# A change to a kernel

A Trainium2 kernel in raw Bass. Each change is traced through the code before it is run; then its result is given, and at the end why.

## The kernel

This version passes the check below.

~~~python
from contextlib import ExitStack
import concourse.bass as bass
from concourse import mybir
F32 = mybir.dt.float32
F32R = mybir.dt.float32r
I32 = mybir.dt.int32
U32 = mybir.dt.uint32
ALU = mybir.AluOpType
ACT = mybir.ActivationFunctionType
P = 128
QUAD = 4
GROUP = 4
EARLY = (3, 5, 6)
WARMING = 10
RAW = 3
TABLES = 3
RING = 12
ACT_CHUNKS = (1, 1)
def table_split(rows):
    n = next(n for n in range(P, 0, -1) if rows % n == 0)
    return n, rows // n
def dlrm_tower(nc, dense, ids, ids_by_table, gathered_tables, picked_tables, table_of_slot,
               w1z, w1d, w2, b2, w3, out):
    B, D = dense.shape
    NG, NK = len(gathered_tables), len(picked_tables)
    NF = 1 + NG + NK
    NM = NF - 1
    T = B // P
    TQ = P // QUAD
    QROW = QUAD * NM
    BANK_QUADS = 512 // QROW
    GJOBS = TQ // BANK_QUADS
    MM = (NM + 3) // 4
    H1, H2 = w2.shape
    C1 = H1 // P
    slots = [list(range(g, min(g + GROUP, 1 + NG))) for g in range(0, 1 + NG, GROUP)]
    TG = len(slots)
    splits = [table_split(tb.shape[0]) for tb in picked_tables]
    KP, CMAX = max(n for n, _ in splits), max(c for _, c in splits)
    W = 32
    with ExitStack() as ctx:
        def sb(name, shape, dt=F32):
            return ctx.enter_context(nc.sbuf_tensor(name, shape, dt))
        def psum(name, shape):
            return ctx.enter_context(nc.psum_tensor(name, shape, F32))
        def sem(name):
            return ctx.enter_context(nc.semaphore(name))
        ids_sb = sb("ids_sb", [P, T, ids.shape[1]], I32)
        rows = sb("rows", [P, 2, 1 + NG, D])
        feat = sb("feat", [P, T, P, W])
        ident = sb("ident", [P, P])
        warm = sb("warm", [P, P])
        w1z_sb = sb("w1z_sb", [P, MM, H1])
        w1z_hi = sb("w1z_hi", [P, MM, H1], F32R)
        w1d_sb = sb("w1d_sb", [P, H1])
        w2_sb = sb("w2_sb", [P, C1, H2])
        b2_sb = sb("b2_sb", [P, H2])
        w3_sb = sb("w3_sb", [P, H2])
        h1 = sb("h1", [P, H1])
        h1t = sb("h1t", [P, C1, P])
        h2 = sb("h2", [P, H2])
        h2w = sb("h2w", [P, H2])
        y = sb("y", [P, T])
        row_ids_int = sb("row_ids_int", [P, CMAX], I32)
        row_ids = {c: sb(f"row_ids_{c}", [P, c]) for c in sorted({c for _, c in splits})}
        with ExitStack() as of_picks:
            def pick_sb(name, shape, dt=F32):
                return of_picks.enter_context(nc.sbuf_tensor(name, shape, dt))
            ids_bc = pick_sb("ids_bc", [P, RAW, B], I32)
            distance = pick_sb("distance", [P, B])
            table = pick_sb("table", [P, RAW, CMAX * D])
            table_hi = pick_sb("table_hi", [P, TABLES, CMAX * D], F32R)
            table_lo = pick_sb("table_lo", [P, TABLES, CMAX * D], F32R)
            onehot = pick_sb("onehot", [P, RING, B], F32R)
        w1z_lo = sb("w1z_lo", [P, MM, H1], F32R)
        gram_hi = sb("gram_hi", [P, TQ, QROW], F32R)
        gram_lo = sb("gram_lo", [P, TQ, QROW], F32R)
        z_hi = sb("z_hi", [P, MM, P], F32R)
        z_lo = sb("z_lo", [P, MM, P], F32R)
        ps_t = psum("ps_t", [P, 2, GROUP * P])
        ps_g = psum("ps_g", [P, 3, 512])
        ps_h1 = psum("ps_h1", [P, H1])
        ps_h1t = psum("ps_h1t", [P, C1, P])
        ps_h2 = psum("ps_h2", [P, 512])
        ids_in = sem("ids_in")
        ids_bc_in = [sem(f"ids_bc_in_{n}") for n in range(RAW)]
        dense_in = [sem(f"dense_in_{n}") for n in range(2)]
        table_in = [sem(f"table_in_{n}") for n in range(RAW)]
        w1z_in = [sem(f"w1z_in_{n}") for n in range(2)]
        first_half_in = sem("first_half_in")
        w1d_in = sem("w1d_in")
        w2_in = sem("w2_in")
        gathered = [[sem(f"gathered_{t}_{g}") for g in range(TG)] for t in range(T)]
        ident_zeroed = sem("ident_zeroed")
        ident_ready = sem("ident_ready")
        pads_zeroed = sem("pads_zeroed")
        z_filled = sem("z_filled")
        w1_hi_ready = sem("w1_hi_ready")
        w1_lo_ready = sem("w1_lo_ready")
        ids_made = sem("ids_made")
        row_ids_ready = sem("row_ids_ready")
        warm_ready = sem("warm_ready")
        hi_ready = sem("hi_ready")
        lo_ready = sem("lo_ready")
        first_hi_ready = sem("first_hi_ready")
        first_lo_ready = sem("first_lo_ready")
        onehot_ready = [sem(f"onehot_ready_{n}") for n in range(2)]
        distance_ready = sem("distance_ready")
        onehot_used = sem("onehot_used")
        picked_taken = sem("picked_taken")
        transposed = sem("transposed")
        turned = [sem(f"turned_{n}") for n in range(2)]
        products = sem("products")
        products_hi = sem("products_hi")
        products_taken = sem("products_taken")
        z_hi_ready = [sem(f"z_hi_ready_{n}") for n in range(2)]
        z_lo_ready = [sem(f"z_lo_ready_{n}") for n in range(2)]
        l1_done = sem("l1_done")
        h1_ready = sem("h1_ready")
        h1_transposed = sem("h1_transposed")
        h1t_ready = sem("h1t_ready")
        l2_done = sem("l2_done")
        h2_sum = sem("h2_sum")
        h2_ready = sem("h2_ready")
        y_ready = sem("y_ready")
        out_done = sem("out_done")
        def chunk(k, i):
            return sum(c for _, c in splits[:k]) + i
        def wait_picked(eng, k):
            eng.wait_ge(onehot_used, chunk(k, splits[k][1]))
        def wait_chunk_free(eng, k, i):
            if chunk(k, i) >= RING:
                eng.wait_ge(onehot_used, chunk(k, i) - RING + 1)
        def chunks_until(k, i, who):
            act_from = splits[k][1] - ACT_CHUNKS[k % 2]
            before = sum(splits[j][1] - ACT_CHUNKS[j % 2] if who == 0 else ACT_CHUNKS[j % 2] for j in range(k))
            return before + (min(i + 1, act_from) if who == 0 else max(0, i + 1 - act_from))
        def table_cols(k):
            c = splits[k][1]
            return (slice(0, c // 2 * D), slice(c // 2 * D, c * D)) if k == 0 else (slice(0, c * D),)
        def table_loads(k):
            return sum(32 if splits[j][0] % 16 else 16 for j in range(k % RAW, k + 1, RAW))
        H = GJOBS // 2
        PAIRS_AFTER = {H: [(0, 0, H, (0, 1))], H + 1: [(0, 0, H, (2, 3))],
                       GJOBS - 1: [(0, H, H, (0, 1, 2, 3)), (1, 0, GJOBS, (0, 1, 2, 3))]}
        halves = (slice(0, MM // 2), slice(MM // 2, MM))
        block = ctx.enter_context(nc.Block())
        def steps(pick, turn, product, l1, turn_h1, l2, copies_turns=True):
            for k in range(NK):
                pick(k)
                if 0 < k <= TG:
                    turn(0, k - 1)
            for g in range(NK - 1, TG):
                turn(0, g)
            for t in range(T):
                for n in range(GJOBS):
                    product(t, n)
                    if n == 0 and t > 0:
                        turn_h1(t - 1)
                    if n in EARLY and t + 1 < T:
                        turn(t + 1, EARLY.index(n))
                if t > 0:
                    l2(t - 1)
                if t + 1 < T:
                    for g in range(len(EARLY), TG - 1):
                        turn(t + 1, g)
                l1(t)
                if t + 1 < T and copies_turns:
                    turn(t + 1, TG - 1)
            turn_h1(T - 1)
            l2(T - 1)
        def nothing(*_):
            pass
        @block.sync
        def _(sp):
            def load_ids(k):
                sp.dma_start(ids_bc[:, k % RAW, :], ids_by_table[k:k + 1, :].to_broadcast([P, B])).then_inc(ids_bc_in[k % RAW], 16)
            def load_table(k):
                n, c = splits[k]
                if k >= RAW:
                    for who in range(2):
                        sp.wait_ge(onehot_ready[who], chunks_until(k - RAW, splits[k - RAW][1] - 1, who))
                    sp.wait_ge(hi_ready, k - RAW + 1)
                    sp.wait_ge(lo_ready, k - RAW + 1)
                if k == 0:
                    load_ids(0)
                src = picked_tables[k].rearrange("(p c) d -> p (c d)", c=c)
                cut = n // 16 * 16
                for part, cols in enumerate(table_cols(k)):
                    loaded = first_half_in if k == 0 and part == 0 else table_in[k % RAW]
                    sp.dma_start(table[0:cut, k % RAW, cols], src[0:cut, cols]).then_inc(loaded, 16)
                    if cut < n:
                        sp.dma_start(table[cut:n, k % RAW, cols], src[cut:n, cols]).then_inc(loaded, 16)
                if k > 0:
                    load_ids(k)
            load_table(0)
            load_table(1)
            for t in range(2):
                sp.dma_start(rows[:, t, 0, :], dense[t * P:(t + 1) * P, :]).then_inc(dense_in[t], 16)
            for k in range(2, NK):
                if k in (3, 5):
                    n = k // 2 - 1
                    sp.dma_start(w1z_sb[:, halves[n], :], w1z[:, halves[n], :]).then_inc(w1z_in[n], 16)
                load_table(k)
            sp.dma_start(w1d_sb[:], w1d).then_inc(w1d_in, 16)
            sp.dma_start(w2_sb[:], w2.rearrange("(c p) h -> p c h", p=P)).then_inc(w2_in, 16)
            sp.dma_start(b2_sb[:], b2.to_broadcast([P, H2])).then_inc(w2_in, 16)
            sp.dma_start(w3_sb[:], w3.to_broadcast([P, H2])).then_inc(w2_in, 16)
            for t in range(2, T):
                sp.wait_ge(transposed, TG * (t - 2) + 1)
                sp.dma_start(rows[:, t % 2, 0, :], dense[t * P:(t + 1) * P, :]).then_inc(dense_in[t % 2], 16)
            for t in range(T):
                sp.wait_ge(y_ready, t + 1)
                sp.dma_start(out[t * P:(t + 1) * P, :], y[:, t:t + 1]).then_inc(out_done, 16)
            sp.wait_ge(out_done, 16 * T)
        @block.gpsimd
        def _(pool):
            for n, (c, tile) in enumerate(row_ids.items()):
                if n > 0:
                    pool.wait_ge(row_ids_ready, n)
                pool.iota(row_ids_int[:, 0:c], pattern=[[1, c]], base=0, channel_multiplier=c).then_inc(ids_made, 1)
                pool.wait_ge(ids_made, n + 1)
                pool.tensor_copy(tile[:], row_ids_int[:, 0:c]).then_inc(row_ids_ready, 1)
            pool.memset(feat[:, T // 2:T, :, NF:W], 0.0).then_inc(pads_zeroed, 1)
            pool.wait_ge(ids_in, 16)
            for t in range(T):
                for g, ss in enumerate(slots):
                    if t >= 2:
                        pool.wait_ge(transposed, TG * (t - 2) + g + 1)
                    for s in ss:
                        if s > 0:
                            i = table_of_slot[s]
                            pool.indirect_dma_start(
                                out=rows[:, t % 2, s, :], out_offset=None, in_=gathered_tables[s - 1],
                                in_offset=bass.IndirectOffsetOnAxis(ap=ids_sb[:, t, i:i + 1].bitcast(U32), axis=0),
                            ).then_inc(gathered[t][g], 16)
                    if t == 0 and g == 0:
                        pool.memset(ident[:], 0.0).then_inc(ident_zeroed, 1)
                        pool.wait_ge(ident_zeroed, 1)
                        pool.affine_select(out=ident[:], in_=ident[:], compare_op=ALU.not_equal, fill=1.0, base=0,
                                           pattern=[[-1, P]], channel_multiplier=1).then_inc(ident_ready, 1)
        def bank(job):
            return job % 3
        def wait_bank(eng, job):
            last = job - 3
            if last < 0:
                return
            if last < NK:
                eng.wait_ge(picked_taken, last + 1)
            else:
                eng.wait_ge(products_taken, last - NK + 1)
        def turner(n):
            return 1 if n < TG else (TG - 1 - n % TG) % 2
        def wait_turned(eng, n):
            eng.wait_ge(turned[turner(n)], len([i for i in range(n + 1) if turner(i) == turner(n)]))
        def turned_out(eng, copy, t, g, who):
            n, ss = t * TG + g, slots[g]
            if turner(n) == who:
                eng.wait_ge(transposed, n + 1)
                copy(feat[:, t, :, ss[0]:ss[-1] + 1].rearrange("p b f -> p f b"),
                     ps_t[:, n % 2, 0:len(ss) * P].rearrange("p (f b) -> p f b", b=P)).then_inc(turned[who], 1)
        @block.tensor
        def _(pe):
            pe.wait_ge(warm_ready, 1)
            for _ in range(WARMING):
                pe.matmul(ps_h1[:, 0:P], warm[:], warm[:], start=True, stop=True)
            def pick(k):
                n, c = splits[k]
                if k > 0:
                    pe.wait_ge(hi_ready, k + 1)
                wait_bank(pe, k)
                order = ([(i, 0) for i in range(c)] + [(i, 1) for i in range(c)] if k == 0 else
                         [(i, part) for i in range(c) for part in range(2)])
                for m, (i, part) in enumerate(order):
                    if k == 0 and i in (0, c // 2):
                        pe.wait_ge(((first_hi_ready, hi_ready), (first_lo_ready, lo_ready))[part][int(i > 0)], 1)
                    if part == 0:
                        who = int(i >= c - ACT_CHUNKS[k % 2])
                        pe.wait_ge(onehot_ready[who], chunks_until(k, i, who))
                    elif k > 0 and i == 0:
                        pe.wait_ge(lo_ready, k + 1)
                    mm = pe.matmul(ps_g[:, bank(k), :], (table_hi, table_lo)[part][0:n, k % TABLES, i * D:(i + 1) * D],
                                   onehot[0:n, chunk(k, i) % RING, :], start=(m == 0), stop=(m == 2 * c - 1))
                    if part == 1:
                        mm.then_inc(onehot_used, 1)
            def turn(t, g):
                n, ss = t * TG + g, slots[g]
                if n == 0:
                    pe.wait_ge(ident_ready, 1)
                if g == 0:
                    pe.wait_ge(dense_in[t % 2], 16 * (t // 2 + 1))
                pe.wait_ge(gathered[t][g], 16 * len([s for s in ss if s > 0]))
                if n >= 2:
                    wait_turned(pe, n - 2)
                for i, s in enumerate(ss):
                    last = pe.transpose(ps_t[:, n % 2, i * P:(i + 1) * P], rows[:, t % 2, s, :], ident[:])
                last.then_inc(transposed, 1)
            def product(t, n):
                if n == 0:
                    if t == 0:
                        pe.wait_ge(picked_taken, NK)
                        pe.wait_ge(pads_zeroed, 2)
                    wait_turned(pe, (t + 1) * TG - 1)
                    wait_turned(pe, (t + 1) * TG - 2)
                job = NK + t * GJOBS + n
                wait_bank(pe, job)
                for q in range(BANK_QUADS):
                    b = QUAD * (n * BANK_QUADS + q)
                    quad_all = feat[:, t, b:b + QUAD, :].rearrange("p b f -> p (b f)")
                    quad_used = feat[:, t, b:b + QUAD, 1:NF]
                    last = pe.matmul(ps_g[:, bank(job), q * QROW:(q + 1) * QROW], quad_all, quad_used,
                                     start=True, stop=True)
                last.then_inc(products, 1)
            def l1(t):
                if t == 0:
                    pe.wait_ge(w1d_in, 16)
                else:
                    pe.wait_ge(h1_ready, t)
                pe.matmul(ps_h1[:], feat[:, t, :, 0], w1d_sb[:], start=True, stop=False)
                if t == 0:
                    pe.wait_ge(w1_lo_ready, 2)
                for ready, z, weights in ((z_hi_ready, z_hi, (w1z_hi, w1z_lo)), (z_lo_ready, z_lo, (w1z_hi,))):
                    for n in range(2):
                        pe.wait_ge(ready[n], t + 1)
                    for mm in range(MM):
                        if z is z_lo and mm == MM // 2 and t + 1 < T:
                            turn(t + 1, TG - 1)
                        for w in weights:
                            last = pe.matmul(ps_h1[:], z[:, mm, :], w[:, mm, :], start=False,
                                             stop=(z is z_lo and mm == MM - 1))
                last.then_inc(l1_done, 1)
            def turn_h1(t):
                pe.wait_ge(h1_ready, t + 1)
                if t > 0:
                    pe.wait_ge(h1t_ready, t)
                for c in range(C1):
                    last = pe.transpose(ps_h1t[:, c, :], h1[:, c * P:(c + 1) * P], ident[:])
                last.then_inc(h1_transposed, 1)
            def l2(t):
                if t == 0:
                    pe.wait_ge(w2_in, 48)
                else:
                    pe.wait_ge(h2_sum, t)
                pe.wait_ge(h1t_ready, t + 1)
                for c in range(C1):
                    last = pe.matmul(ps_h2[:, 0:H2], h1t[:, c, :], w2_sb[:, c, :], start=(c == 0), stop=(c == C1 - 1))
                last.then_inc(l2_done, 1)
            steps(pick, turn, product, l1, turn_h1, l2, copies_turns=False)
        def bank_products(job):
            return ps_g[:, bank(NK + job), 0:BANK_QUADS * QROW].rearrange("p (q c) -> p q c", c=QROW)
        def pairs_out(eng, copy, t, n, who, parts_out=(0, 1)):
            for part, first_bank, banks, ss in PAIRS_AFTER.get(n, ()):
                if part not in parts_out:
                    continue
                gram, z, ready, there = ((gram_hi, z_hi, z_hi_ready, products_hi),
                                         (gram_lo, z_lo, z_lo_ready, products_taken))[part]
                if t > 0:
                    eng.wait_ge(l1_done, t)
                elif part == 0:
                    eng.wait_ge(z_filled, 3)
                eng.wait_ge(there, t * GJOBS + first_bank + banks)
                q0, q1 = first_bank * BANK_QUADS, (first_bank + banks) * BANK_QUADS
                for s in ss:
                    k = len(range(s, NM, 4))
                    for i in range(QUAD):
                        if (i + s) % 2 == who:
                            if t > 0:
                                parts = [(NF, 0, k)]
                            elif s == 0 and z is z_hi:
                                parts = [(NF, 0, 1), (W, 1, k)]
                            else:
                                parts = [(W, 0, k)]
                            for rows_out, m, end in parts:
                                src = gram[W * i:W * i + rows_out, q0:q1, i * NM:(i + 1) * NM]
                                src = src[:, :, s + 4 * m:min(NM, s + 4 * end):4]
                                dst = z[W * s:W * s + rows_out, m:end, QUAD * q0:QUAD * q1]
                                dst = dst.rearrange("p m (q i) -> p m q i", i=QUAD)[:, :, :, i]
                                last = copy(dst, src.rearrange("p q m -> p m q"))
                if first_bank + banks == GJOBS:
                    last.then_inc(ready[who], 1)
        @block.vector
        def _(dve):
            def pick(k):
                n, c = splits[k]
                if k == 0:
                    dve.memset(warm[:], 0.0).then_inc(warm_ready, 1)
                    dve.memset(feat[:, 0:T // 2, :, NF:W], 0.0).then_inc(pads_zeroed, 1)
                    dve.wait_ge(row_ids_ready, len(row_ids))
                dve.wait_ge(ids_bc_in[k % RAW], 16 * (k // RAW + 1))
                for i in range(c - ACT_CHUNKS[k % 2]):
                    wait_chunk_free(dve, k, i)
                    dve.tensor_scalar(onehot[0:n, chunk(k, i) % RING, :], ids_bc[0:n, k % RAW, :],
                                      row_ids[c][0:n, i:i + 1], None, ALU.is_equal).then_inc(onehot_ready[0], 1)
                    if i == (c - ACT_CHUNKS[k % 2] - 1 if k == 0 else 1):
                        if k >= TABLES:
                            wait_picked(dve, k - TABLES)
                        for part, cols in enumerate(table_cols(k)):
                            first = k == 0 and part == 0
                            dve.wait_ge(first_hi_ready if first else hi_ready, k + 1)
                            dve.tensor_tensor(table_lo[0:n, k % TABLES, cols], table[0:n, k % RAW, cols],
                                              table_hi[0:n, k % TABLES, cols].bitcast(F32),
                                              ALU.subtract).then_inc(first_lo_ready if first else lo_ready, 1)
            def turn(t, g):
                turned_out(dve, dve.tensor_copy, t, g, 0)
            def split_w1(n):
                dve.wait_ge(w1_hi_ready, n + 1)
                dve.tensor_tensor(w1z_lo[:, halves[n], :], w1z_sb[:, halves[n], :],
                                  w1z_hi[:, halves[n], :].bitcast(F32), ALU.subtract).then_inc(w1_lo_ready, 1)
            def product(t, n):
                if t == 0 and n == 0:
                    for who in range(2):
                        dve.wait_ge(onehot_ready[who], chunks_until(NK - 1, splits[-1][1] - 1, who))
                    dve.wait_ge(lo_ready, NK)
                    split_w1(0)
                    wait_picked(dve, NK - 1)
                    dve.memset(z_hi[0:W, 0, :].bitcast(F32), 1.0).then_inc(z_filled, 1)
                    for z in (z_hi, z_lo):
                        dve.memset(z[W * (NM % 4):P, MM - 1, :].bitcast(F32), 0.0).then_inc(z_filled, 1)
                    split_w1(1)
                job = t * GJOBS + n
                if t > 0:
                    for other in range(2):
                        dve.wait_ge(z_lo_ready[other], t)
                pairs_out(dve, dve.tensor_copy, t, n, 0, (0,))
                dve.wait_ge(products_hi, job + 1)
                dve.tensor_tensor(gram_lo[:, n * BANK_QUADS:(n + 1) * BANK_QUADS, :], bank_products(job),
                                  gram_hi[:, n * BANK_QUADS:(n + 1) * BANK_QUADS, :].bitcast(F32),
                                  ALU.subtract).then_inc(products_taken, 1)
                pairs_out(dve, dve.tensor_copy, t, n, 0, (1,))
            def l2(t):
                if t == 0:
                    dve.wait_ge(w2_in, 48)
                else:
                    dve.wait_ge(y_ready, t)
                dve.wait_ge(l2_done, t + 1)
                dve.tensor_tensor(h2[:], ps_h2[:, 0:H2], b2_sb[:], ALU.add).then_inc(h2_sum, 1)
                dve.wait_ge(h2_sum, t + 1)
                dve.scalar_tensor_tensor(out=h2w[:], in0=h2[:], scalar=0.0, in1=w3_sb[:], op0=ALU.max, op1=ALU.mult,
                                         accum_out=y[:, t:t + 1]).then_inc(y_ready, 1)
            steps(pick, turn, product, nothing, nothing, l2)
        @block.scalar
        def _(act):
            act.dma_start(ids_sb[:], ids.rearrange("(t p) n -> p t n", p=P)).then_inc(ids_in, 16)
            def take_pick(k):
                wait_picked(act, k)
                act.copy(feat[:, :, :, 1 + NG + k],
                         ps_g[:, bank(k), :].rearrange("p (t b) -> p t b", t=T)).then_inc(picked_taken, 1)
            def split_table(k):
                n, c = splits[k]
                if k >= TABLES:
                    wait_picked(act, k - TABLES)
                for part, cols in enumerate(table_cols(k)):
                    first = k == 0 and part == 0
                    act.wait_ge(first_half_in if first else table_in[k % RAW], table_loads(k))
                    act.copy(table_hi[0:n, k % TABLES, cols],
                             table[0:n, k % RAW, cols]).then_inc(first_hi_ready if first else hi_ready, 1)
            def build_onehot(k):
                n, c = splits[k]
                act.wait_ge(ids_bc_in[k % RAW], 16 * (k // RAW + 1))
                for i in range(c - ACT_CHUNKS[k % 2], c):
                    wait_chunk_free(act, k, i)
                    m = chunks_until(k, i, 1)
                    if m > 1:
                        act.wait_ge(onehot_ready[1], m - 1)
                    act.activation(distance[0:n, :], ids_bc[0:n, k % RAW, :], ACT.Abs, bias=row_ids[c][0:n, i:i + 1],
                                   scale=-1.0).then_inc(distance_ready, 1)
                    act.wait_ge(distance_ready, m)
                    act.activation(onehot[0:n, chunk(k, i) % RING, :], distance[0:n, :], ACT.Relu, bias=1.0,
                                   scale=-1.0).then_inc(onehot_ready[1], 1)
            def split_w1(n):
                act.wait_ge(w1z_in[n], 16)
                act.copy(w1z_hi[:, halves[n], :], w1z_sb[:, halves[n], :]).then_inc(w1_hi_ready, 1)
            def pick(k):
                if k == 0:
                    split_table(0)
                    act.wait_ge(row_ids_ready, len(row_ids))
                    build_onehot(0)
                if k + 1 < NK:
                    split_table(k + 1)
                    build_onehot(k + 1)
                if k > 0:
                    take_pick(k - 1)
                if k >= NK - 2:
                    split_w1(k - (NK - 2))
            def turn(t, g):
                turned_out(act, act.copy, t, g, 1)
            def product(t, n):
                if t == 0 and n == 0:
                    take_pick(NK - 1)
                job = t * GJOBS + n
                if t > 0:
                    for other in range(2):
                        act.wait_ge(z_hi_ready[other], t)
                act.wait_ge(products, job + 1)
                act.copy(gram_hi[:, n * BANK_QUADS:(n + 1) * BANK_QUADS, :], bank_products(job)).then_inc(products_hi, 1)
                pairs_out(act, act.copy, t, n, 1)
            def l1(t):
                act.wait_ge(l1_done, t + 1)
                if t > 0:
                    act.wait_ge(h1_transposed, t)
                act.activation(h1[:], ps_h1[:], ACT.Relu).then_inc(h1_ready, 1)
            def turn_h1(t):
                act.wait_ge(h1_transposed, t + 1)
                if t > 0:
                    act.wait_ge(l2_done, t)
                act.copy(h1t[:], ps_h1t[:]).then_inc(h1t_ready, 1)
            steps(pick, turn, product, l1, turn_h1, nothing)
PICKED = 8
def kernel(**inputs):
    import numpy as np
    import concourse.bacc as bacc
    from concourse import mybir as mb
    from concourse.bass_utils import run_bass_kernel_spmd
    names = [f"tbl_{i}" for i in range(sum(n.startswith("tbl_") for n in inputs))]
    by_size = sorted(range(len(names)), key=lambda i: inputs[names[i]].shape[0])
    picked = sorted(by_size[:PICKED])
    by_gather = sorted(by_size[PICKED:])
    table_of_slot = [None] + by_gather + picked
    nf = len(table_of_slot)
    w1 = np.asarray(inputs["W_top1"])
    first, second = np.triu_indices(nf, k=1)
    pair_at = np.zeros((nf, nf), int)
    pair_at[first, second] = np.arange(len(first))
    feature = np.array([0] + [1 + i for i in table_of_slot[1:]])
    a, b = feature[first], feature[second]
    w1z = np.zeros((128, (nf + 2) // 4, w1.shape[1]), w1.dtype)
    w1z[32 * ((second - 1) % 4) + first, (second - 1) // 4] = w1[pair_at[np.minimum(a, b), np.maximum(a, b)]]
    w1z[nf, 0] = inputs["b_top1"]
    ids = np.asarray(inputs["ids"])
    arrays = {
        "dense": inputs["r_dense"], "ids": ids, "ids_by_table": ids.T[picked],
        **{n: inputs[n] for n in names},
        "w1z": w1z, "w1d": w1[len(first):], "w2": inputs["W_top2"],
        "b2": np.asarray(inputs["b_top2"])[None, :], "w3": np.asarray(inputs["W_top3"]).T,
    }
    arrays = {n: np.ascontiguousarray(x) for n, x in arrays.items()}
    nc = bacc.Bacc("TRN2", target_bir_lowering=False, num_devices=1)
    ap = {n: nc.dram_tensor(n, x.shape, mb.dt.from_np(x.dtype), kind="ExternalInput").ap() for n, x in arrays.items()}
    out = nc.dram_tensor("out", (arrays["dense"].shape[0], 1), mb.dt.float32, kind="ExternalOutput").ap()
    dlrm_tower(nc, ap["dense"], ap["ids"], ap["ids_by_table"], [ap[names[i]] for i in by_gather],
               [ap[names[i]] for i in picked], table_of_slot, ap["w1z"], ap["w1d"], ap["w2"], ap["b2"], ap["w3"], out)
    r = run_bass_kernel_spmd(nc, [arrays], core_ids=[0])
    return r.results[0]["out"]
~~~

## The check

Each version is built for the chip and then run in the instruction-level simulator with its race detector on. The run must end, and the outputs must be finite and agree with the reference within bounds. A version can fail by a data race, a semaphore race, a deadlock, NaN or inf, wrong values, a read of memory that it has not written, or a refusal by the build. The simulator fills memory that was never written with NaN and refuses most reads of bytes that still belong to an earlier tile.

## Change 1, to the kernel above

~~~diff
--- before.py
+++ after.py
@@ -140,6 +140,13 @@
             return (slice(0, c // 2 * D), slice(c // 2 * D, c * D)) if k == 0 else (slice(0, c * D),)
         def table_loads(k):
             return sum(32 if splits[j][0] % 16 else 16 for j in range(k % RAW, k + 1, RAW))
+        def h1_parts(t):
+            return [slice(0, C1)] if t < T - 1 else [slice(0, C1 // 2), slice(C1 // 2, C1)]
+        def ps_h1_of(t, n):
+            part = h1_cols(h1_parts(t)[n])
+            return ps_h1[:, part] if n == 0 else ps_t[:, (T * TG) % 2, 0:part.stop - part.start]
+        def h1_cols(part):
+            return slice(part.start * P, part.stop * P)
         H = GJOBS // 2
         PAIRS_AFTER = {H: [(0, 0, H, (0, 1))], H + 1: [(0, 0, H, (2, 3))],
                        GJOBS - 1: [(0, H, H, (0, 1, 2, 3)), (1, 0, GJOBS, (0, 1, 2, 3))]}
@@ -316,34 +323,40 @@
                     pe.wait_ge(w1d_in, 16)
                 else:
                     pe.wait_ge(h1_ready, t)
-                pe.matmul(ps_h1[:], feat[:, t, :, 0], w1d_sb[:], start=True, stop=False)
+                parts = [(ps_h1_of(t, n), h1_cols(part)) for n, part in enumerate(h1_parts(t))]
+                for into, cols in parts:
+                    pe.matmul(into, feat[:, t, :, 0], w1d_sb[:, cols], start=True, stop=False)
                 if t == 0:
                     pe.wait_ge(w1_lo_ready, 2)
                 for ready, z, weights in ((z_hi_ready, z_hi, (w1z_hi, w1z_lo)), (z_lo_ready, z_lo, (w1z_hi,))):
-                    for n in range(2):
-                        pe.wait_ge(ready[n], t + 1)
-                    for mm in range(MM):
-                        if z is z_lo and mm == MM // 2 and t + 1 < T:
-                            turn(t + 1, TG - 1)
-                        for w in weights:
-                            last = pe.matmul(ps_h1[:], z[:, mm, :], w[:, mm, :], start=False,
-                                             stop=(z is z_lo and mm == MM - 1))
-                last.then_inc(l1_done, 1)
+                    for who in range(2):
+                        pe.wait_ge(ready[who], t + 1)
+                    for into, cols in parts:
+                        for mm in range(MM):
+                            if z is z_lo and mm == MM // 2 and t + 1 < T:
+                                turn(t + 1, TG - 1)
+                            for w in weights:
+                                last = pe.matmul(into, z[:, mm, :], w[:, mm, cols], start=False,
+                                                 stop=(z is z_lo and mm == MM - 1))
+                        if z is z_lo:
+                            last.then_inc(l1_done, 1)
             def turn_h1(t):
-                pe.wait_ge(h1_ready, t + 1)
                 if t > 0:
                     pe.wait_ge(h1t_ready, t)
-                for c in range(C1):
-                    last = pe.transpose(ps_h1t[:, c, :], h1[:, c * P:(c + 1) * P], ident[:])
-                last.then_inc(h1_transposed, 1)
+                for n, part in enumerate(h1_parts(t)):
+                    pe.wait_ge(h1_ready, t + n + 1)
+                    for c in range(part.start, part.stop):
+                        last = pe.transpose(ps_h1t[:, c, :], h1[:, c * P:(c + 1) * P], ident[:])
+                    last.then_inc(h1_transposed, 1)
             def l2(t):
                 if t == 0:
                     pe.wait_ge(w2_in, 48)
                 else:
                     pe.wait_ge(h2_sum, t)
-                pe.wait_ge(h1t_ready, t + 1)
-                for c in range(C1):
-                    last = pe.matmul(ps_h2[:, 0:H2], h1t[:, c, :], w2_sb[:, c, :], start=(c == 0), stop=(c == C1 - 1))
+                for n, part in enumerate(h1_parts(t)):
+                    pe.wait_ge(h1t_ready, t + n + 1)
+                    for c in range(part.start, part.stop):
+                        last = pe.matmul(ps_h2[:, 0:H2], h1t[:, c, :], w2_sb[:, c, :], start=(c == 0), stop=(c == C1 - 1))
                 last.then_inc(l2_done, 1)
             steps(pick, turn, product, l1, turn_h1, l2, copies_turns=False)
         def bank_products(job):
@@ -495,15 +508,17 @@
                 act.copy(gram_hi[:, n * BANK_QUADS:(n + 1) * BANK_QUADS, :], bank_products(job)).then_inc(products_hi, 1)
                 pairs_out(act, act.copy, t, n, 1)
             def l1(t):
-                act.wait_ge(l1_done, t + 1)
                 if t > 0:
                     act.wait_ge(h1_transposed, t)
-                act.activation(h1[:], ps_h1[:], ACT.Relu).then_inc(h1_ready, 1)
+                for n, part in enumerate(h1_parts(t)):
+                    act.wait_ge(l1_done, t + n + 1)
+                    act.activation(h1[:, h1_cols(part)], ps_h1_of(t, n), ACT.Relu).then_inc(h1_ready, 1)
             def turn_h1(t):
-                act.wait_ge(h1_transposed, t + 1)
                 if t > 0:
                     act.wait_ge(l2_done, t)
-                act.copy(h1t[:], ps_h1t[:]).then_inc(h1t_ready, 1)
+                for n, part in enumerate(h1_parts(t)):
+                    act.wait_ge(h1_transposed, t + n + 1)
+                    act.copy(h1t[:, part, :], ps_h1t[:, part, :]).then_inc(h1t_ready, 1)
             steps(pick, turn, product, l1, turn_h1, nothing)
 PICKED = 8
 def kernel(**inputs):
~~~

### Trace

1. Hunks in order.
- Helpers: `h1_parts(t)` gives one slice for t < T-1 and two for the last tile. `ps_h1_of` puts part 0 in `ps_h1` and part 1 in `ps_t[:, (T*TG)%2, ...]`. `h1_cols` scales a slice by P.
- PE `l1`: matmuls per part, and one `l1_done` increment per part.
- PE `turn_h1`: wait on `h1_ready` per part, transposes into `ps_h1t`, and `h1_transposed` per part.
- PE `l2`: wait on `h1t_ready` per part.
- ACT `l1`: wait on `l1_done` and write `h1` per part.
- ACT `turn_h1`: wait on `h1_transposed`, then copy `ps_h1t` to `h1t` per part.

2. Shapes. The input shapes are not printed. `ps_g` is viewed as (t b) over 512 columns, so B = 512 and T = 4. PSUM has 8 banks: `ps_t` takes 2, `ps_g` 3, and `ps_h1`, `ps_h1t` and `ps_h2` one each. H1 is at most 512, since one matmul writes all of `ps_h1`. Taking H1 = 512, C1 = 4 and `ps_h1t` [P, 4, 128] is exactly one 2 KiB bank. A smaller H1 leaves it within one bank too. With 26 tables NM = 26, QROW = 104, BANK_QUADS = 4, GJOBS = 8, NG = 18 and TG = 5.

3. Helper values. For t = 0..2 the list is [0:4], so the columns are 0:512 and the code reduces to the old form. For t = 3 the parts are [0:2] and [2:4]: part 0 is `ps_h1[:, 0:256]` and part 1 is `ps_t[:, 0, 0:256]`, because 20 % 2 = 0. The helpers name each other only when called, so definition order is harmless.

4. Is `ps_t` bank 0 free when PE starts part 1 of l1(3)? The last writers of `ps_t` are turns n = 18 (bank 0) and n = 19 (bank 1). Their readers are the `turned_out` copies. `product(3, 0)` on PE runs `wait_turned(pe, 19)` and `wait_turned(pe, 18)` before l1(3), and no turn follows. Both banks have been drained by then.

5. Accumulation flags in l1(3). Each part opens with `start=True` in its own bank, so neither clears the other's written bits. The z_hi matmuls of part 0 and part 1 follow, then those of z_lo. The final stop is at mm = MM-1 for each part. The weight slices `w[:, mm, cols]` are 256 wide and match the output.

6. Does the turn nested inside the parts loop run twice? It needs `t + 1 < T`, and those tiles have one part. It runs once, at mm = MM // 2 as before.

7. `l1_done` counts. Tiles 0, 1 and 2 bring it to 3, part 0 of tile 3 to 4 and part 1 to 5. ACT waits for t+n+1 = 4, then 5. `pairs_out` waits for at most 3. All increments come from PE in order, so each threshold has one meaning.

8. ACT l1(3). It waits `h1_transposed >= 3`, then `l1_done >= 4`, and reads `ps_h1` while PE may still be writing part 1. Those matmuls go to `ps_t` bank 0, a different bank. It then waits for 5 and reads `ps_t` bank 0, which PE has finished. `h1_ready` becomes 4, then 5. PE at l1(3) waited for `h1_ready >= 3`, so the old `ps_h1` had been read.

9. PE turn_h1(3). It waits `h1t_ready >= 3`, then `h1_ready >= 4`, and transposes c = 0, 1 from `h1[:, 0:256]`. ACT may be writing `h1[:, 256:512]` then; those bytes are disjoint. `h1_transposed` becomes 4. Next PE waits `h1_ready >= 5`, transposes c = 2, 3 into `ps_h1t[:, 2:4, :]`, and the count becomes 5.

10. ACT turn_h1(3) beside it. The queue after the second activation is `l2_done >= 3`, `h1_transposed >= 4`, copy `ps_h1t[:, 0:2, :]`, `h1_transposed >= 5`, copy `ps_h1t[:, 2:4, :]`. What separates the first copy from PE's transposes of c = 2, 3? PE's only gate is `h1_ready >= 5`, set by the second activation, which precedes the copy on ACT. ACT's gate is `h1_transposed >= 4`, set before those transposes. Neither waits for the other.

11. Bank geometry of that pair. The columns are disjoint (0:256 against 256:512), but both lie in the single bank of `ps_h1t`, on all 128 partitions. The Trainium skill's PSUM page says that a TensorE write and a ScalarE read in one bank and quadrant at once collide even at disjoint columns, and that guarding must be by bank. The old code waited for all four transposes before its one copy, so it had no such pair.

12. Would they overlap in time? PE can transpose c = 0, 1 while ACT handles the second activation, so `h1_transposed` is probably at 4 when that activation ends. Its completion then releases PE's c = 2, 3, while ACT's next instruction is the copy of 256 columns. The two start nearly together.

13. Remaining places. l2(3) on PE waits `h1t_ready` at 4 and 5, matching ACT's two increments. Matmuls c = 0..3 keep start only at c = 0. `h1t` reuse is guarded by `l2_done >= 3`. PE's l2(2) needs `h1t_ready >= 3`, `h2_sum >= 2` and precedes l1(3), so no cycle appears. DVE's counts are unchanged.

14. Weighing. Values and counts come out right, and the second half of layer 1 has its own bank. The transposes did not get one: ACT's copy of `ps_h1t[:, 0:2, :]` and PE's transposes of c = 2, 3 share a bank with nothing ordering them, in the last tile. The forecast is a PSUM bank conflict reported as a data race; the remaining doubt is whether the detector judges by bank or only by bytes.

Verdict before the run: it fails with a data race (chance of passing: 17 in 100).

### Result

The version failed with a data race.

~~~text
PsumBankConflict: PSUM bank conflict (core 0): PE WRITE(ps_h1t) and the earlier Activation READ(ps_h1t) both use PSUM bank 6, partitions 0-31, and nothing orders them: the earlier instruction is Activation instruction #188 and engine PE is only synchronized with Activation instructions through #187.
Prior Instruction I-1888 : ACT TensorCopy wait:S[h1_transposed]>=4 out=[dt.float32@h1t_set:[[512, 128], [1, 256]]] in=[dt.float32@ps_h1t_set:[[512, 128], [1, 256]]]  update:S[h1t_ready]++1
Current Instruction I-1061 :  PE Matmult wait:S[h1_ready]>=5 out=[dt.float32@ps_h1t_set+256:[[512, 128], [1, 128]]] in=[dt.float32@ident_set:[[128, 128], [1, 128]], dt.float32@h1_set+256:[[512, 128], [1, 128]]] start_tensor_calc=True stop_tensor_calc=True is_transpose=True tile_size=(128, 128) tile_position=(0, 0) 
~~~

## Trying a fix

Steps 10 and 11 found this fault. Activation #188 is the copy of `ps_h1t[:, 0:2, :]` after `h1_transposed` 4. PE, synchronized only through #187 by `h1_ready` 5, writes offset 256 of bank 6. The second half needs its own bank; `ps_t` bank 1 is drained.

~~~diff
--- before.py
+++ after.py
@@ -146,4 +146,9 @@
             part = h1_cols(h1_parts(t)[n])
             return ps_h1[:, part] if n == 0 else ps_t[:, (T * TG) % 2, 0:part.stop - part.start]
+        def ps_h1t_of(t, n):
+            part = h1_parts(t)[n]
+            if n == 0:
+                return ps_h1t[:, part, :]
+            return ps_t[:, (T * TG + 1) % 2, 0:(part.stop - part.start) * P].rearrange("p (c b) -> p c b", b=P)
         def h1_cols(part):
             return slice(part.start * P, part.stop * P)
@@ -347,5 +352,5 @@
                     pe.wait_ge(h1_ready, t + n + 1)
                     for c in range(part.start, part.stop):
-                        last = pe.transpose(ps_h1t[:, c, :], h1[:, c * P:(c + 1) * P], ident[:])
+                        last = pe.transpose(ps_h1t_of(t, n)[:, c - part.start, :], h1[:, c * P:(c + 1) * P], ident[:])
                     last.then_inc(h1_transposed, 1)
             def l2(t):
@@ -519,5 +524,5 @@
                 for n, part in enumerate(h1_parts(t)):
                     act.wait_ge(h1_transposed, t + n + 1)
-                    act.copy(h1t[:, part, :], ps_h1t[:, part, :]).then_inc(h1t_ready, 1)
+                    act.copy(h1t[:, part, :], ps_h1t_of(t, n)).then_inc(h1t_ready, 1)
             steps(pick, turn, product, l1, turn_h1, nothing)
 PICKED = 8
~~~

ACT now reads `ps_h1t` while PE writes `ps_t` bank 1. That bank's last use is turn 19, whose copy PE awaited in `product(3, 0)`; layer 1's second half holds bank 0 instead. No semaphore count or PSUM total changes, and both engines take the same view from one helper. The small risk is a further pair hidden behind this one, such as the half-wise use of `h1` or `h1t`, whose columns are disjoint. Chance of passing: 91 in 100.

The patched version passed the check.

The run confirms that the conflict is gone and that no second fault appeared in the check; the patched version was not run on a chip. The patch cures the fault: the second half's transposes and their copy use another bank, with no added wait, so the split and its allowed overlap remain. It gives up only the idle `ps_t` bank 1 at the end. The own bank is a choice and not a need, as the try had it: a wait of PE for `h1t_ready` 4 before the transposes of c = 2, 3 would also order the pair, but would take away that overlap.

## Why change 1 failed

The rule comes from the Trainium skill's PSUM page: accesses by two engines to one bank and quadrant must be kept apart, even at disjoint columns. Before the change, ACT's single copy waited for all four transposes, and none followed it in the last tile.

On a chip, an overlap would do harm: the page reports `PSUM_COLLISION` and mostly wrong data for the reader (this kernel not run on a chip).

The trace in hindsight. The forecast was right. Steps 10 and 11 decided it, and they hold. Step 2 rests on a guess for "With 26 tables" and TG = 5, since the input shapes are not printed; the message bears out T = 4 through its thresholds, and it shows the 512 columns of `ps_h1t`, but it does not show TG. The bank index in step 3 holds anyway, as 4 * TG is even. Step 12's timing is a guess and is not needed, because the checker reports a missing order. The failing result settles step 14's doubt: the check judges by bank, not by bytes.

To carry over. When work on a PSUM tile is split so that one engine may use one part while another engine uses the other, as TensorE and ScalarE do here, check that the parts lie in different banks or different 32-partition quadrants, or that the later access waits for the earlier one; disjoint columns are not enough.
